# A change to a kernel

A Trainium2 kernel in raw Bass. Each change is traced through the code before it is run; then its result is given, and at the end why.

## The inputs

From the reference program:

~~~python
kernel_name = 'mk_early_fusion_embed_d1_tok_img1024_r4_af8871'
~~~

The reference program's inputs, by name, type and shape:

~~~text
x: float32 [32, 96, 96, 3]
x_txt: int32 [32, 32]
L0_tok_W_proj: float32 [256, 768]
L0_tok_b_proj: float32 [256]
L0_tok_pos_emb: float32 [36, 256]
L0_txt_weights: float32 [1026, 256]
L0_attn_W_x: float32 [512, 256]
L0_attn_b_x: float32 [512]
L0_attn_W_g: float32 [512, 256]
L0_attn_b_g: float32 [512]
L0_attn_conv_w: float32 [512, 1, 3]
L0_attn_conv_b: float32 [512]
L0_attn_A_raw: float32 [512, 16]
L0_attn_B_ssm: float32 [512, 16]
L0_attn_C_ssm: float32 [512, 16]
L0_attn_W_dt: float32 [512, 256]
L0_attn_b_dt: float32 [512]
L0_attn_W_out: float32 [256, 512]
L0_attn_b_out: float32 [256]
L0_attn_ln_g: float32 [256]
L0_attn_ln_b: float32 [256]
L0_ffn_router_w: float32 [4, 256]
L0_ffn_rn_g: float32 [256]
L0_ffn_rn_b: float32 [256]
L0_ffn_w1: float32 [4, 256, 512]
L0_ffn_ln_g: float32 [4, 512]
L0_ffn_ln_b: float32 [4, 512]
L0_ffn_w2: float32 [4, 512, 256]
L0_ffn_on_g: float32 [256]
L0_ffn_on_b: float32 [256]
~~~

## The kernel

This version passes the check below. Parts that the changes do not touch are left out, as marked.

~~~python
from contextlib import ExitStack
import concourse.bass as bass
from concourse import mybir
F32 = mybir.dt.float32
F32R = mybir.dt.float32r
I32 = mybir.dt.int32
ALU = mybir.AluOpType
ACT = mybir.ActivationFunctionType
AX = mybir.AxisListType.X
P = 128
def build_kernel(nc, ins, out):
    B, IMG, _, CH = ins["x"].shape
    LT = ins["x_txt"].shape[1]
    D, PD = ins["L0_tok_W_proj"].shape
    PS = 16
    HP = IMG // PS
    LI = HP * HP
    L = LI + LT
    H, S = ins["L0_attn_A_raw"].shape
    E, _, HF = ins["L0_ffn_w1"].shape
    N = L * B
    NT = N // P
    TPT = P // B
    NTI = LI // TPT
    DC, HC = D // P, H // P
    EPS = 1e-5
    BLOCKS = [(n, min(512, N - n)) for n in range(0, N, 512)]
    NB = len(BLOCKS)
    GB = B // 2
    ROWS = GB * HP
    CK = PD // P
    KT = CK // 2
    PWC = PS * CH
    NH0 = NT - NTI
    QN, QH = 16, H // HC // 16
    QC = QH * HC
    stack = ExitStack()
    with stack:
        def sb(name, shape, dt=F32):
            return stack.enter_context(nc.sbuf_tensor(name, shape, dt))
        sems = {}
        def sem(name):
            if name not in sems:
                sems[name] = stack.enter_context(nc.semaphore(name))
            return sems[name]
        ident = sb("ident", [P, P])
        vec = sb("vec", [P, 52])
        cw = sb("cw", [P, HC, 3])
        rowid = sb("rowid", [P, 1])
        mv0 = sb("mv0", [P, NT, 2])
        sd0 = sb("sd0", [P, NT])
        rs0 = sb("rs0", [P, NT])
        nmr0 = sb("nmr0", [P, NT])
        bst = sb("bst", [P, 6])
        bst1 = sb("bst1", [P, 2, 6])
        bst2 = sb("bst2", [P, 2, 6])
        bst3 = sb("bst3", [P, 2, 6])
        mv1 = sb("mv1", [P, NT, 2])
        sd1 = sb("sd1", [P, NT])
        rs1 = sb("rs1", [P, NT])
        mv2 = sb("mv2", [P, NT, 2])
        sd2 = sb("sd2", [P, NT])
        rs2 = sb("rs2", [P, NT])
        v2n = sb("v2n", [P, NT])
        rs2r = sb("rs2r", [P, NT])
        ones_b = sb("ones_b", [B, LT + 2])
        mv3 = sb("mv3", [P, NT, 2])
        sd3 = sb("sd3", [P, NT])
        rs3 = sb("rs3", [P, NT])
        epsc = sb("epsc", [P, 1])
        onec = sb("onec", [P, 1])
        dts = sb("dts", [P, HC, NB])
        dt1 = sb("dt1", [P, HC])
        dtc = sb("dtc", [P, HC])
        rwT = sb("rwT", [P, DC, E])
        rg = sb("rg", [P, DC, E])
        rg_hl = sb("rg_hl", [P, DC, 2, E], F32R)
        cbc = sb("cbc", [P, E])
        bout_b = sb("bout_b", [P, D])
        lng_b = sb("lng_b", [P, D])
        lnb_b = sb("lnb_b", [P, D])
        ong_b = sb("ong_b", [P, D])
        onb_b = sb("onb_b", [P, D])
        varE = sb("varE", [P, NT, E])
        stdE = sb("stdE", [P, NT, E])
        s3 = sb("s3", [P, 2, 3, E], F32R)
        lg = sb("lg", [P, NT, E])
        gx = sb("gx", [P, NT, E])
        rank = sb("rank", [P, NT, E])
# ... lines 90 to 98 left out
        base = (nc.sbuf_base + 63) // 64 * 64
        def at(name, shape, offset, dt=F32):
            return nc.alloc_sbuf_tensor_at(name, shape, dt, offset=offset)
        def size(*shape):
            n = 4
            for s in shape:
                n *= s
            return (n + 63) // 64 * 64
        def place(start, end, *wanted):
            got = []
            for name, shape, *dt in wanted:
                got.append(at(name, shape, start, *dt))
                start += size(*shape[1:])
            assert start <= end, (wanted[-1][0], start, end)
            return got
        R1 = base
        R2 = R1 + 2 * size(DC, N)
        R3 = R2 + 6 * size(DC, H)
        R4 = R3 + size(5 * N + 4 * B)
        R5 = R4 + size(H * B)
        R6 = R5 + 3 * size(L * QC)
        R7 = R6 + size(2, D) + size(D)
        TOP = nc.sbuf_usable_end
        xT_hi, xT_lo = place(R1, R2, ("xT_hi", [P, DC, N], F32R), ("xT_lo", [P, DC, N], F32R))
        y = at("y", [P, H // HC, L], R1)
        WT = place(R2, R3, *[(f"WT{w}_{v}", [P, DC, H], F32R) for w in ("dt", "x", "g") for v in ("hi", "lo")])
        WT = [WT[0:2], WT[2:4], WT[4:6]]
        w1c, gfb = place(R2, R3, ("w1c", [P, E, DC, HF]), ("gfb", [P, E, HF]))
        h0r, xb, r1, x2s, yT_hi, acc = place(R2, R2 + size(E, DC, HF), ("h0r", [P, 2, D]), ("xb", [P, 2, D]),
                                          ("r1", [P, 2, D]), ("x2s", [P, 2, D]), ("yT_hi", [P, 2, HC, P], F32R), ("acc", [P, 2, 2, D]))
        (w1p,) = place(R3 + size(E, DC, HF), R4, ("w1p", [P, E, DC, HF]))
        (Bst,) = place(R2 + size(E, DC, HF), R3, ("Bst", [P, E, HF], F32R))
        (XI,) = place(R3, R4, ("XI", [ROWS, 2, HP, PD]))
        ur, hb, gb0 = place(R3, R4, ("ur", [P, 2, N + 2 * B]), ("hb", [P, 2, N]), ("gb0", [P, N]))
        w1g_hi, w1g_lo, x2T_hi, x2T_lo, stdT = place(
            R3, R4, ("w1g_hi", [P, E, DC, HF], F32R), ("w1g_lo", [P, E, DC, HF], F32R),
            ("x2T_hi", [P, 2, DC, 2 * P], F32R), ("x2T_lo", [P, 2, DC, 2 * P], F32R), ("stdT", [P, 2, 2 * P], F32R))
        patchT, WpT, Wpr, Wr0, Wr1, Wr2, posD = place(
            R4, R5, ("patchT", [P, CK, LI, B]), ("WpT", [P, CK, D]), ("Wpr", [P, DC, PD]), ("Wr0", [P, HC, D]),
            ("Wr1", [P, HC, D]), ("Wr2", [P, HC, D]), ("posD", [B, LT, B]))
        Wr = [Wr0, Wr1, Wr2]
        spt, spj = place(R4, R5, ("spt", [P, 4, 512]), ("spj", [P, 2, 512]))
        (U2,) = place(R4, R5, ("U2", [L, HC, H // HC, B]))
        w2_hi, w2_lo, hid_hi, hid_lo, G_hi, G_lo = place(
            R4, R5, ("w2_hi", [P, E, HC, D], F32R), ("w2_lo", [P, E, HC, D], F32R),
            ("hid_hi", [P, 2, HC, 2 * P], F32R), ("hid_lo", [P, 2, HC, 2 * P], F32R),
            ("G_hi", [P, DC, E * D], F32R), ("G_lo", [P, DC, E * D], F32R))
        w2raw = at("w2raw", [P, E, HC, D], R4 + size(E, HC, D))
        w1cT = place(R4 + 2 * size(E, HC, D), R5, *[(f"w1cT{e}", [P, HC, D]) for e in range(E)])
        OH, tabl, posb, bpb, sel, h0s, xs, tok, tf, zrow = place(
            R5, R6, ("OH", [LT + 2, LT * B]), ("tabl", [LT + 2, D]), ("posb", [LI, D]), ("bpb", [LI, D]),
            ("sel", [LI, LI, B]), ("h0s", [P, NH0, D]), ("xs", [P, 2, D]), ("tok", [B, LT], I32), ("tf", [B, 8, LT]),
            ("zrow", [QN, (L - 1) * QC // 4]))
        Eb, gb1 = place(R5, R6, ("Eb", [P, HC, L, S]), ("gb1", [P, N]))
        gb = [gb0, gb1]
        Tb = place(R5, R6, *[(f"Tb{i}", [L, L, QC]) for i in range(3)])
        h1, Wo_hi, Wo_lo = place(R5, R6, ("h1", [P, NT, D]), ("Wo_hi", [P, HC, D], F32R), ("Wo_lo", [P, HC, D], F32R))
        zjunk, rwt = place(R6, TOP, ("zjunk", [P, 2, D]), ("rwt", [E, D]))
        (Kk,) = place(R6, TOP, ("Kk", [P, HC, L]))
        (kt,) = place(R6, TOP, ("kt", [L, QN, HC, QH]))
        lb12, lbr = place(R3 + 2 * size(E, DC, HF), R4, ("lb12", [3 * E, HF]), ("lbr", [3 * E, HF], F32R))
        (Wor0,) = place(R3 + 2 * size(E, DC, HF) + 2 * size(2, DC, 2 * P), R4, ("Wor0", [P, H]))
        (Wor1,) = place(R6, TOP, ("Wor1", [P, H]))
        Wor = [Wor0, Wor1]
        vec_rows, araw, bcs, amat, atmp, adt, wmix, winv, kio = place(
            R7, TOP, ("vec_rows", [52, P]), ("araw", [P, HC, S]), ("bcs", [P, 2, HC, S]), ("amat", [P, HC, S]),
            ("atmp", [P, HC, S]), ("adt", [P, HC, S]), ("wmix", [P, HC, S]), ("winv", [P, HC, S]), ("kio", [P, L]))
        (yT_lo,) = place(R7, TOP, ("yT_lo", [P, HC, P], F32R))
        h0d = nc.dram_tensor("h0_spill", [NT, P, D], F32).ap()
        kpd = nc.dram_tensor("ssm_kernels", [QN, 2 * L - 1, QC], F32).ap()
        bank = [stack.enter_context(nc.psum_tensor(f"bank{i}", [P, 512], F32)) for i in range(8)]
        x = ins["x"]
        img = x.rearrange("(g b) (hp py) w c -> g (b hp) py (w c)", g=2, py=PS)
        w_dram = [ins[n].rearrange("(c p) d -> p c d", p=P) for n in ("L0_attn_W_dt", "L0_attn_W_x", "L0_attn_W_g")]
        def rows(name):
            a = ins[name]
            while len(a.shape) > 1:
                a = a.rearrange("a b -> (a b)")
            return a.rearrange("(r p) -> r p", p=P)
        def vecs(name):
            first = 0
            for n in VECS:
                count = rows(n).shape[0]
                if n == name:
                    return first, count
                first += count
        VECS = ["L0_attn_b_x", "L0_attn_b_g", "L0_attn_b_dt", "L0_attn_conv_b", "L0_ffn_rn_g", "L0_ffn_rn_b"]
        NV = sum(rows(n).shape[0] for n in VECS)
        bx0, bg0, bdt0, cb0, rng0, rnb0 = (vecs(n)[0] for n in VECS)
        state = lambda n: ins[n].rearrange("(c p) s -> p c s", p=P)
        TILE_ORDER = list(range(NTI, NT)) + list(range(NTI))
        BLOCK_ORDER = [3, 4, 0, 1, 2]
        H0_OUT = [(0, NH0), (NH0, NH0 + 3), (NH0 + 3, NH0 + 6), (NH0 + 6, NT)]
        def ready_tiles(nb):
            t0, t1 = BLOCKS[nb][0] // P, (BLOCKS[nb][0] + BLOCKS[nb][1]) // P
            return 1 + max(TILE_ORDER.index(t) for t in range(t0, t1))
        PREP = [("pos", 0), ("pos", 1), ("vec",)] + [("wp", c) for c in range(0, CK, 2)]
        IMAGES = [("img", half, g, wp) for g in range(2) for wp in range(HP) for half in range(2)]
        WEIGHTS = [("w", w, dc) for w in range(3) for dc in range(DC)]
        A_RING = PREP + IMAGES + WEIGHTS
        LAST_IMAGES = (len(PREP) + len(IMAGES) - 2, len(PREP) + len(IMAGES) - 1)
        def a_reader(q):
            kind = A_RING[q][0]
            if kind == "img":
                return "act" if q % 2 else "dve"
            return "act" if kind == "wp" else "dve"
        def a_read(q):
            who = a_reader(q)
            return who, sum(a_reader(k) == who for k in range(q + 1))
        A_STEPS = [("ring", q) for q in range(len(PREP))]
        ahead = list(range(len(PREP), len(A_RING)))
        for k in range(NT + 3):
            A_STEPS += [(f"a{s + 1}", TILE_ORDER[k - s]) for s in (3, 2, 1, 0) if 0 <= k - s < NT]
            count = 3 if k < NH0 else 1
            A_STEPS += [("ring", q) for q in ahead[:count]]
            ahead = ahead[count:]
            if k in (NT, NT + 1):
                A_STEPS.append(("dt", k - NT))
        assert not ahead
        FB = [list(range(i, min(i + 2, NT))) for i in range(0, NT, 2)]
        PAIR0 = {1: 0, 2: 3, 3: 5}
        EXPERTS = [("hid", 0, 0), ("hid", 0, 1), ("hid", 1, 0), ("hid", 1, 1), ("w2", 0), ("hid", 2, 0), ("hid", 2, 1),
                   ("w2", 1), ("hid", 3, 0), ("hid", 3, 1), ("w2", 2), ("w2", 3)]
        BESIDE = [["x2"], [], ["x2T0", "x2T1"], ["z00"], ["z10"], ["z01"], ["z11"], ["std", "+yT0"],
# ... lines 223 to 236 left out
        PROLOGUE = {(-2, 7): [("gram", 0)], (-2, 8): [("gram", 1)], (-2, 9): [("gram", 2)], (-2, 10): [("gram", 3)],
                    (-1, 2): [("w2split", 0)], (0, 3): [("w2split", 1)]}
        F_STEPS = []
# ... lines 240 to 249 left out
        AUX = [s for s in F_STEPS if s[0] in ("yT", "out", "x2T", "z0", "z1", "stdT", "gram")]
        C_STEPS = [("proj", 0), ("proj", 1), ("turn", 0), ("proj", 2), ("turn", 1), ("proj", 3), ("kernels",), ("turn", 2),
                   ("turn", 3)]
        KERNEL_SUMS = {("turn", 0): [0], ("turn", 1): [1, 2], (3, 1): [3]}
        MIX_LAG = 3
        def reached(nb, lag):
            n0, w = BLOCKS[nb]
            return max(0, n0 - lag * B), (N if nb == NB - 1 else n0 + w - lag * B)
        C_RING = []
# ... lines 259 to 263 left out
        def c_reader(q):
            if C_RING[q][0] != "uT":
                return "dve"
            _, j, k = C_RING[q]
            return "act" if (k < 3, True, k % 2 == 0, k % 2 == 0)[j] else "dve"
        def c_read(q):
            who = c_reader(q)
            return who, sum(c_reader(k) == who for k in range(q + 1))
        G_RING = [("rw",), ("cbc",), ("wo", 0), ("wo", 1)] + [("w1T", e, k) for e in range(E) for k in range(2)]
        BEHIND = {15: [0], 19: [1], 29: [2, 3]}
        GRAM = [(0, 0, 1.0), (1, 0, 2.0), (1, P, 1.0)]
        AUX = G_RING + AUX
        AUX_READ = {"yT": "aux_read_dve", "stdT": "aux_read_act", "out": "aux_read_dve", "x2T": "logits",
                    "z0": "aux_read_dve", "z1": "aux_read_dve", "gram": "aux_read_dve", "rw": "aux_read_dve",
                    "cbc": "aux_read_dve", "wo": "aux_read_dve"}
        def reader(job):
            if job[0] == "w1T":
                return ("aux_read_act", "aux_read_dve")[job[2]]
            return AUX_READ[job[0]]
        def aux_read(q):
            name = reader(AUX[q])
            return name, sum(reader(j) == name for j in AUX[:q + 1])
        def hid_job(b, e, k):
            return (b * E + e) * 2 + k
        def store(eng, i):
            if i < 0:
                return
            eng.wait_ge(sem("result"), i + 1)
            src = acc[:, i // 2 % 2, i % 2, :]
            eng.dma_start(out[:, TPT * i:TPT * (i + 1), :].rearrange("b t d -> t b d"), src).then_inc(
                sem(f"out_stored{i % 4}"), 16)
        def h0_out(eng):
            for n in range(len(H0_OUT)):
                eng.wait_ge(sem(f"h0_stored{n}"), 32 if n == len(H0_OUT) - 1 else 16)
        def split3(pe, out_ap, a_hi, a_lo, b_hi, b_lo, start, stop):
            pe.matmul(out_ap, a_hi, b_hi, start=start, stop=False)
            pe.matmul(out_ap, a_hi, b_lo, start=False, stop=False)
            return pe.matmul(out_ap, a_lo, b_hi, start=False, stop=stop)
        def copy_b(act, o, i, bias):
            return act.activation(o, i, ACT.Identity, bias=bias)
        def log1p(act, q):
            w = BLOCKS[BLOCK_ORDER[q // HC]][1]
            act.wait_ge(sem("dt_exp"), q + 1)
            act.activation(spt[:, q % 4, 0:w], spt[:, q % 4, 0:w], ACT.Ln, bias=onec[:]).then_inc(sem("dt_ln"), 1)
        def patches(ps, half, g, wp):
            dst = patchT[:].rearrange("p c (hp wp) b -> p c hp wp b", wp=HP)[
                :, half * KT:(half + 1) * KT, :, wp, g * GB:(g + 1) * GB]
            return dst, ps[:, 0:KT * ROWS].rearrange("p (k b hp) -> p k hp b", k=KT, hp=HP)
        def mix(dve, c):
            j, (a, b) = c // NB, reached(c % NB, 2)
            dve.wait_ge(sem("gated"), c + 1)
            h = hb[:, j % 2, a:b]
            dve.tensor_tensor(h, h, ur[:, j % 2, B + a:B + b], ALU.add).then_inc(sem("mixed"), 1)
        def turned(eng, j, who, behind=()):
            for k in range(B // 4):
# ... lines 319 to 322 left out
                dst = U2[:, j, :, 4 * k:4 * k + 4]
                src = bank[4 + q % 4][0:L, :].rearrange("p (b h) -> p h b", b=4)
                ins_ = (eng.activation(dst, src, ACT.Identity) if who == "act" else eng.tensor_copy(dst, src))
                ins_.then_inc(sem(f"c_read_{who}"), 1)
                for c in behind[:1]:
                    mix(eng, c)
                behind = behind[1:]
            for c in behind:
                mix(eng, c)
        Z_ORDER = [s for s in F_STEPS if s[0] in ("z0", "z1")]
        def z_count(kind, i):
            return Z_ORDER.index((kind, i)) + 1
        def var_count(kind, i):
            return 2 * z_count(kind, i)
        def spread(a, w):
            return a.rearrange("p (t o) -> p t o", o=1).broadcast_to([P, w, E])
        block = stack.enter_context(nc.Block())
        @block.sync
        def _(sp):
            sp.dma_start(tok[:], ins["x_txt"]).then_inc(sem("tok_in"), 16)
            at_row = 0
            for n in VECS:
                a = rows(n)
                sp.dma_start(vec_rows[at_row:at_row + a.shape[0], :], a).then_inc(sem("vecs_in"), 16)
                at_row += a.shape[0]
            sp.dma_start(tabl[:], ins["L0_txt_weights"][0:LT + 2, :]).then_inc(sem("table_in"), 16)
            for g in range(2):
                for wp in range(HP):
                    sp.dma_start(XI[:, g, wp].rearrange("p (y k) -> p y k", k=PWC),
                                 img[g][:, :, wp * PWC:(wp + 1) * PWC]).then_inc(sem(f"img_in{g}{wp // 2}"), 16)
            for w in range(3):
                sp.dma_start(Wr[w][:], w_dram[w]).then_inc(sem(f"w_in{w}"), 16)
            for n, (m0, m1) in enumerate(H0_OUT):
                sp.wait_ge(sem("h0_copied"), m1)
                t0 = TILE_ORDER[m0]
                if m0 % NH0 + m1 - m0 <= NH0:
                    sp.dma_start(h0d[t0:t0 + m1 - m0].rearrange("t p d -> p t d"),
                                 h0s[:, m0 % NH0:m0 % NH0 + m1 - m0, :]).then_inc(sem(f"h0_stored{n}"), 16)
                else:
                    cut = NH0 - m0 % NH0
                    sp.dma_start(h0d[t0:t0 + cut].rearrange("t p d -> p t d"),
                                 h0s[:, m0 % NH0:, :]).then_inc(sem(f"h0_stored{n}"), 16)
                    sp.dma_start(h0d[t0 + cut:t0 + m1 - m0].rearrange("t p d -> p t d"),
                                 h0s[:, 0:m1 - m0 - cut, :]).then_inc(sem(f"h0_stored{n}"), 16)
                if n == 0:
                    for k in range(2):
                        sp.dma_start(bcs[:, k], state(("L0_attn_B_ssm", "L0_attn_C_ssm")[k])).then_inc(sem("bcs_in"), 16)
                    sp.dma_start(cw[:], ins["L0_attn_conv_w"].rearrange("(c p) o k -> p c (o k)", p=P)).then_inc(
                        sem("cw_in"), 16)
                    for t, name in ((bout_b, "L0_attn_b_out"), (lng_b, "L0_attn_ln_g"), (lnb_b, "L0_attn_ln_b"),
                                    (ong_b, "L0_ffn_on_g"), (onb_b, "L0_ffn_on_b")):
                        sp.dma_start(t[:], ins[name].partition_broadcast(P)).then_inc(sem("rows_in"), 16)
                    sp.wait_ge(sem("zrow"), 1)
                    for k in range(4):
                        part = (L - 1) * QC // 4
                        sp.dma_start(kpd.rearrange("q k c -> q (k c)")[:, L * QC + k * part:L * QC + (k + 1) * part],
                                     zrow[:]).then_inc(sem("zrow_stored"), 16)
            sp.wait_ge(sem("kt_ready"), 1)
            sp.wait_ge(sem("zrow_stored"), 64)
            sp.dma_start(kpd[:, 0:L, :].rearrange("q k c -> k q c"),
                         kt[:].rearrange("k q j h -> k q (j h)")).then_inc(sem("kernels_stored"), 16)
            sp.wait_ge(sem("kernels_stored"), 16)
            sp.dma_start(rwt[:], ins["L0_ffn_router_w"]).then_inc(sem("router_in"), 16)
            for q in range(QN):
                if q == 0:
                    sp.wait_ge(sem("kernel_sum"), HC)
                if q == 2:
                    sp.wait_ge(sem("gated"), HC * NB)
                if q >= 3:
                    sp.wait_ge(sem("ssm_mm"), 2 * (q - 2))
                src = bass.AP(kpd.tensor, kpd.offset + q * (2 * L - 1) * QC, [[QC, L], [1, L * QC]])
                sp.dma_start(Tb[q % 3][:].rearrange("s t c -> s (t c)"), src).then_inc(sem(f"toep_in{q % 3}"), 16)
                if q == 2:
                    sp.wait_ge(sem("g_mm"), HC * NB)
                if 2 <= q < 2 + E:
                    sp.dma_start(w1c[:, q - 2], ins["L0_ffn_w1"][q - 2].rearrange("(c p) h -> p c h", p=P)).then_inc(
                        sem("w1_in"), 16)
                if q == 2 + E:
                    sp.dma_start(gfb[:], ins["L0_ffn_ln_g"].partition_broadcast(P)).then_inc(sem("gfb_in"), 16)
                    sp.wait_ge(sem("c_ps"), len(C_RING))
                    for n in range(3):
                        sp.dma_start(lb12[n * E:(n + 1) * E, :], ins["L0_ffn_ln_b"]).then_inc(sem("lb_in"), 16)
                if q == QN - 4:
                    sp.wait_ge(sem("g_ps"), 2)
                    for c in range(DC):
                        sp.dma_start(Wor[c][:], ins["L0_attn_W_out"][c * P:(c + 1) * P, :]).then_inc(sem("wo_in"), 16)
            sp.wait_ge(sem("ssm_mm"), 2 * QN)
            sp.dma_start(w2raw[:], ins["L0_ffn_w2"].rearrange("e (c p) d -> p e c d", p=P)).then_inc(sem("w2_in"), 16)
            sp.wait_ge(sem("g_ps"), len(G_RING))
            sp.wait_ge(sem("w1g_mult"), DC)
            h0_out(sp)
            for i in range(NT):
                if i >= 2:
                    sp.wait_ge(sem("h1"), i - 1)
                sp.dma_start(h0r[:, i % 2, :], h0d[i]).then_inc(sem(f"h0_back{i % 2}"), 16)
                store(sp, i - 6)
            for i in range(NT - 6, NT):
                store(sp, i)
            for k in range(4):
                sp.wait_ge(sem(f"out_stored{k}"), 16 * len(range(k, NT, 4)))
        @block.gpsimd
        def _(pool):
            pool.memset(ident[:], 0.0).then_inc(sem("ident0"), 1)
            pool.wait_ge(sem("ident0"), 1)
            pool.affine_select(out=ident[:], in_=ident[:], compare_op=ALU.not_equal, fill=1.0, base=0,
                               pattern=[[-1, P]], channel_multiplier=1).then_inc(sem("ident"), 1)
            pool.iota(rowid[:], pattern=[[0, 1]], base=0, channel_multiplier=1,
                      allow_small_or_imprecise_dtypes=True).then_inc(sem("consts"), 1)
            pool.iota(tf[:, 7, :], pattern=[[1, LT]], base=0, channel_multiplier=0,
                      allow_small_or_imprecise_dtypes=True).then_inc(sem("consts"), 1)
            pool.memset(zrow[:], 0.0).then_inc(sem("zrow"), 1)
            pool.memset(epsc[:], EPS).then_inc(sem("consts"), 1)
            pool.memset(onec[:], 1.0).then_inc(sem("consts"), 1)
            pool.iota(kio[:], pattern=[[-1, L]], base=L - 1, channel_multiplier=0,
                      allow_small_or_imprecise_dtypes=True).then_inc(sem("consts"), 1)
            pool.iota(eid[:], pattern=[[1, E]], base=0, channel_multiplier=0,
                      allow_small_or_imprecise_dtypes=True).then_inc(sem("consts"), 1)
            pool.memset(m12[:], 0.0).then_inc(sem("m12"), 1)
            for n in range(3):
                pool.wait_ge(sem("m12"), n + 1)
                pool.affine_select(out=m12[:], in_=m12[:], compare_op=ALU.not_equal, fill=1.0, base=-E * n,
                                   pattern=[[-1, E]], channel_multiplier=1).then_inc(sem("m12"), 1)
            pool.memset(mA[:], 1.0).then_inc(sem("mAB"), 1)
# ... lines 446 to 472 left out
            def link(ins_):
                linked[0] += 1
                ins_.then_inc(sem("pool_link"), 1)
                pool.wait_ge(sem("pool_link"), linked[0])
            def row_inputs(i):
                pool.wait_ge(sem(f"h0_back{i % 2}"), 16 * (i // 2 + 1))
                pool.wait_ge(sem("nmr0"), 1)
                if i >= 2:
                    pool.wait_ge(sem("r1"), i - 1)
                pool.tensor_scalar(xb[:, i % 2, :], h0r[:, i % 2, :], rs0[:, i:i + 1], nmr0[:, i:i + 1],
                                   ALU.mult, ALU.add).then_inc(sem("xb0"), 1)
                pool.wait_ge(sem("xb0"), i + 1)
                pool.wait_ge(sem("rows_in"), 80)
                pool.tensor_tensor(xb[:, i % 2, :], xb[:, i % 2, :], bout_b[:], ALU.add).then_inc(sem("xb"), 1)
                pool.tensor_tensor(h0r[:, i % 2, :], h0r[:, i % 2, :], lnb_b[:], ALU.add).then_inc(sem("h0b"), 1)
            row_inputs(0)
            for kind, *rest in F_STEPS:
# ... lines 490 to 524 left out
                elif kind == "fin2":
                    for n, t in enumerate(FB[i]):
# ... lines 527 to 530 left out
                        pool.tensor_tensor(a, a, h1[:, t, :], ALU.add).then_inc(sem("result"), 1)
        @block.tensor
        def _(pe):
            def project_dt(q):
# ... lines 535 to 549 left out
            for step in A_STEPS:
                if step[0] == "ring":
# ... lines 552 to 560 left out
                    elif kind == "pos":
                        pe.wait_ge(sem("pos_spread"), 2)
                        k = rest[0]
                        mm = pe.matmul(ps[0:LT + 2, :], ones_b[:, 0:LT + 2],
                                       posD[:].rearrange("p j b -> p (j b)")[:, k * 512:(k + 1) * 512],
                                       start=True, stop=True)
                    elif kind == "wp":
                        pe.wait_ge(sem("wp_in"), 16)
# ... lines 569 to 585 left out
                elif step[0] == "a1":
# ... lines 587 to 591 left out
                    if i >= NTI:
                        pe.wait_ge(sem("onehot"), 2)
                        pe.wait_ge(sem("table_in"), 16)
                        mm = pe.matmul(ps, OH[:, (i - NTI) * P:(i - NTI + 1) * P], tabl[:], start=True, stop=True)
                    else:
                        pe.wait_ge(sem("posb"), 2)
# ... lines 598 to 603 left out
                        mm = pe.matmul(ps, sel[:, TPT * i:TPT * (i + 1), :].rearrange("p t b -> p (t b)"), posb[:],
                                       start=False, stop=True)
                    mm.then_inc(sem("h0_ps"), 1)
                elif step[0] == "a4":
# ... lines 608 to 641 left out
                        pe.wait_ge(sem("kernel_sum"), HC)
# ... lines 643 to 652 left out
                    mm.then_inc(sem("c_ps"), 1)
                    ring += 1
            pe.wait_ge(sem("ur"), HC * NB)
            pe.wait_ge(sem("gate"), HC * NB)
            for q in (len(C_RING) - 2, len(C_RING) - 1):
                who, n = c_read(q)
                pe.wait_ge(sem(f"c_read_{who}"), n)
            aux = 0
            def aux_bank():
                nonlocal aux
                if aux >= 4:
                    name, n = aux_read(aux - 4)
                    pe.wait_ge(sem(name), n)
                aux += 1
                return bank[4 + (aux - 1) % 4]
            def weights(q):
                kind, *rest = G_RING[q]
                ps = aux_bank()
                if kind == "wo":
                    pe.wait_ge(sem("wo_in"), 32)
                    for j in range(2):
                        for c in range(DC):
                            h0_ = (2 * rest[0] + j) * P
                            mm = pe.transpose(ps[:, j * D + c * P:j * D + (c + 1) * P], Wor[c][:, h0_:h0_ + P], ident[:])
                elif kind == "rw":
                    pe.wait_ge(sem("router_in"), 16)
                    for dc in range(DC):
                        mm = pe.transpose(ps[:, dc * E:(dc + 1) * E], rwt[:, dc * P:(dc + 1) * P], ident[0:E, 0:E])
                elif kind == "cbc":
                    pe.wait_ge(sem("rnb_spread"), DC)
                    pe.wait_ge(sem("rwT"), 1)
                    for dc in range(DC):
                        mm = pe.matmul(ps[:, 0:E], zjunk[:, 0, dc * P:(dc + 1) * P], rwT[:, dc, :], start=(dc == 0),
                                       stop=(dc == DC - 1))
                else:
                    e, k = rest
                    pe.wait_ge(sem("w1_centred"), E * DC)
                    for hc in range(2):
                        for dc in range(DC):
                            c0 = (2 * k + hc) * P
                            mm = pe.transpose(ps[:, hc * D + dc * P:hc * D + (dc + 1) * P], w1c[:, e, dc, c0:c0 + P],
                                              ident[:])
                mm.then_inc(sem("g_ps"), 1)
            for v in range(2 * QN):
                q = v // 2
                pe.wait_ge(sem(f"toep_in{q % 3}"), 16 * (q // 3 + 1))
                if v >= 4:
                    pe.wait_ge(sem("y_dve" if v % 2 else "y_act"), (v - 4) // 2 + 1)
                for k in range(4):
                    hq = 4 * v + k
                    for j in range(HC):
                        mm = pe.matmul(bank[v % 4][j * B:(j + 1) * B, k * L:(k + 1) * L], U2[:, j, hq, :],
                                       Tb[q % 3][:, :, j * QH + hq % QH], start=True, stop=True)
                mm.then_inc(sem("ssm_mm"), 1)
                for q in BEHIND.get(v, []):
                    weights(q)
            for q in range(4, len(G_RING)):
                weights(q)
            for kind, *rest in F_STEPS:
                i = rest[0]
                if kind == "yT":
                    ps = aux_bank()
                    if i == 0:
                        pe.wait_ge(sem("y_act"), QN)
                        pe.wait_ge(sem("y_dve"), QN)
                    for tt in range(TPT):
                        mm = pe.transpose(ps[:, tt * P:(tt + 1) * P], y[:, :, L - 1 - (TPT * i + tt)], ident[:])
                    mm.then_inc(sem("yT_ps"), 1)
                elif kind == "out":
                    ps = aux_bank()
                    pe.wait_ge(sem("yT"), i + 1)
                    for j in range(HC):
                        mm = split3(pe, ps[:, 0:D], yT_hi[:, i % 2, j, :], yT_lo[:, j, :], Wo_hi[:, j, :],
                                    Wo_lo[:, j, :], j == 0, j == HC - 1)
                    mm.then_inc(sem("out_mm"), 1)
                elif kind == "x2T":
                    ps = aux_bank()
                    pe.wait_ge(sem("x2"), i + 1)
                    for dc in range(DC):
                        mm = pe.transpose(ps[:, dc * P:(dc + 1) * P], x2s[:, i % 2, dc * P:(dc + 1) * P], ident[:])
                    mm.then_inc(sem("x2T_ps"), 1)
                elif kind == "gram":
                    ps = aux_bank()
                    if i == 0:
                        for q in (len(G_RING) - 2, len(G_RING) - 1):
                            pe.wait_ge(sem(aux_read(q)[0]), aux_read(q)[1])
                    for dc in range(DC):
                        w = (dc + 1) * P
                        for hc in range(HC):
                            mm = pe.matmul(ps[:, dc * D:dc * D + w], w1cT[i][:, hc, dc * P:(dc + 1) * P],
                                           w1cT[i][:, hc, 0:w], start=(hc == 0), stop=(hc == HC - 1))
                    mm.then_inc(sem("gram_mm"), 1)
                elif kind in ("z0", "z1"):
                    pe.wait_ge(sem("x2T"), i + 1)
                    tok_ = slice(i % 2 * P, (i % 2 + 1) * P)
                    hi, lo = x2T_hi[:, i // 2 % 2, :, tok_], x2T_lo[:, i // 2 % 2, :, tok_]
                    ps = aux_bank()
                    pl = bank[4 + AUX.index(("x2T", i)) % 4][:, D:D + 2 * E]
                    if kind == "z0":
                        pe.wait_ge(sem("router_split"), 2)
                    if i == 0:
                        pe.wait_ge(sem("G_lo"), len(GRAM) * E)
                    cols = slice(0, 512) if kind == "z0" else slice(512, 1024)
                    own = lambda a: a.rearrange("p (e k d) -> p e k d", e=2, k=DC)[:, :, 0, :]
                    for dc in (1, 0):
# ... lines 758 to 775 left out
                elif kind == "hid":
# ... lines 777 to 784 left out
                    for hc in (2 * k, 2 * k + 1):
                        ps = bank[q % 2][:, (hc % 2) * 2 * P:(hc % 2) * 2 * P + w]
                        hs = slice(hc * P, (hc + 1) * P)
                        for dc in range(DC):
                            split3(pe, ps, w1g_hi[:, e, dc, hs], w1g_lo[:, e, dc, hs], x2T_hi[:, b % 2, dc, 0:w],
                                   x2T_lo[:, b % 2, dc, 0:w], dc == 0, False)
                        mm = pe.matmul(ps, Bst[:, e, hs], stdT[:, b % 2, 0:w], start=False, stop=True)
                    mm.then_inc(sem("hid_mm"), 1)
                elif kind == "w2":
# ... lines 794 to 810 left out
        def _(act):
# ... lines 812 to 815 left out
            def copy(o, i):
                return act.activation(o, i, ACT.Identity)
# ... lines 818 to 865 left out
            for step in C_STEPS:
# ... lines 867 to 894 left out
                if step == ("turn", 0):
                    act.wait_ge(sem("adt"), 1)
                    act.activation(wmix[:], adt[:], ACT.Exp).then_inc(sem("a_d"), 1)
                    for j in range(HC):
                        act.wait_ge(sem("exponent"), j + 1)
                        act.activation(Eb[:, j], Eb[:, j], ACT.Exp).then_inc(sem("powers"), 1)
            for v in range(0, 2 * QN, 2):
                act.wait_ge(sem("ssm_mm"), v + 1)
                copy(y[:, 4 * v:4 * v + 4, :].rearrange("p k t -> p (k t)"), bank[v % 4][:, 0:4 * L]).then_inc(
# ... lines 904 to 908 left out
            for q in range(2, len(G_RING)):
                kind, *rest = G_RING[q]
                ps = bank[4 + q % 4]
                if kind == "wo":
                    act.wait_ge(sem("g_ps"), q + 1)
                    act.wait_ge(sem("ssm_mm"), 2 * QN - 2)
                    j = 2 * rest[0]
                    copy(Wo_hi[:, j:j + 2, :].rearrange("p j d -> p (j d)"), ps[:]).then_inc(sem("Wo_hi"), 1)
# ... lines 917 to 992 left out
        def _(dve):
            linked = [0]
            def link(ins_):
                linked[0] += 1
                ins_.then_inc(sem("dve_link"), 1)
                dve.wait_ge(sem("dve_link"), linked[0])
            def mark(ins_):
                linked[0] += 1
                ins_.then_inc(sem("dve_link"), 1)
                return linked[0]
            def need(n):
                dve.wait_ge(sem("dve_link"), n)
            def signal(ins_, name, n):
                ins_.then_inc(sem(name), 1)
                dve.wait_ge(sem(name), n)
# ... lines 1008 to 1089 left out
            dve.wait_ge(sem("a_ln"), 1)
            link(dve.tensor_tensor(amat[:], araw[:], atmp[:], ALU.max))
            link(dve.tensor_scalar(amat[:], amat[:], -1.0, None, ALU.mult))
            dve.wait_ge(sem("dt_read"), HC * NB)
            link(dve.reduce_sum(dt1[:], dts[:], AX))
            link(dve.tensor_scalar(dtc[:], dt1[:], 1.0 / N, 0.001, ALU.mult, ALU.max))
            link(dve.tensor_scalar(dt1[:], dtc[:], 2.0, None, ALU.min))
            dve.tensor_tensor(adt[:], amat[:], dt1[:].rearrange("p (c o) -> p c o", o=1).broadcast_to([P, HC, S]),
                              ALU.mult).then_inc(sem("adt"), 1)
            dve.wait_ge(sem("x"), NT)
            dve.scalar_tensor_tensor(nmr0[:], mv0[:, :, 0], -1.0, rs0[:], ALU.mult, ALU.mult).then_inc(sem("nmr0"), 1)
            dve.wait_ge(sem("a_ps"), len(A_RING))
            for k in range(2):
                dve.memset(ur[:, k].rearrange("p (a c) -> p a c", c=B)[:, ::N // B + 1, :], 0.0).then_inc(
                    sem("ur_pads"), 1)
            def kernel_sum(j):
                if j == 0:
                    link(dve.tensor_scalar(winv[:], amat[:], 1e-6, None, ALU.add))
                    link(dve.reciprocal(winv[:], winv[:]))
                    dve.wait_ge(sem("a_d"), 1)
                    link(dve.scalar_tensor_tensor(wmix[:], wmix[:], 1.0, winv[:], ALU.subtract, ALU.mult))
                    dve.wait_ge(sem("bcs_in"), 32)
                    link(dve.tensor_tensor(wmix[:], wmix[:], bcs[:, 0], ALU.mult))
                    link(dve.tensor_tensor(wmix[:], wmix[:], bcs[:, 1], ALU.mult))
                dve.wait_ge(sem("powers"), j + 1)
                signal(dve.tensor_tensor(Eb[:, j], Eb[:, j],
                                         wmix[:, j].rearrange("p (o s) -> p o s", o=1).broadcast_to([P, L, S]),
                                         ALU.mult), "power_w", j + 1)
                dve.reduce_sum(Kk[:, j, :], Eb[:, j], AX).then_inc(sem("kernel_sum"), 1)
            for step in C_STEPS:
                if step[0] == "proj":
                    j = step[1]
                    for nb in range(NB):
                        c, (a, b) = j * NB + nb, reached(nb, 1)
                        dve.wait_ge(sem("h_init"), c + 1)
                        if nb == NB - 1:
                            dve.wait_ge(sem("ur_pads"), 2)
                        u, h = ur[:, j % 2], hb[:, j % 2, a:b]
                        link(dve.scalar_tensor_tensor(h, u[:, a:b], cw[:, j, 0:1], h, ALU.mult, ALU.add))
                        dve.scalar_tensor_tensor(h, u[:, 2 * B + a:2 * B + b], cw[:, j, 2:3], h, ALU.mult, ALU.add
                                                 ).then_inc(sem("conv"), 1)
                        for k in KERNEL_SUMS.get((j, nb), []):
                            kernel_sum(k)
                        if c >= MIX_LAG:
                            mix(dve, c - MIX_LAG)
                elif step[0] == "turn":
                    last = range(HC * NB - MIX_LAG, HC * NB) if step[1] == HC - 2 else ()
                    turned(dve, step[1], "dve", last)
                    for k in KERNEL_SUMS.get(step, []):
                        kernel_sum(k)
                else:
                    q = C_RING.index(("kT",))
                    dve.wait_ge(sem("c_ps"), q + 1)
                    dve.tensor_copy(kt[:].rearrange("k q j h -> k j q h"),
                                    bank[4 + q % 4][0:L, :].rearrange("k (j q h) -> k j q h", j=HC, h=QH)).then_inc(
                                        sem("kt_ready"), 1)
                    dve.wait_ge(sem("kt_ready"), 1)
                    dve.sem_inc(sem("c_read_dve"), 1)
            for v in range(1, 2 * QN, 2):
                dve.wait_ge(sem("ssm_mm"), v + 1)
                dve.tensor_copy(y[:, 4 * v:4 * v + 4, :].rearrange("p k t -> p (k t)"), bank[v % 4][:, 0:4 * L]).then_inc(
                    sem("y_dve"), 1)
                if v == 9:
                    dve.wait_ge(sem("w1_in"), 16 * E)
                    link(dve.reduce_sum(w1m[:], w1c[:].rearrange("p e c h -> p (e c) h"), AX))
                    link(dve.tensor_scalar(w1m[:], w1m[:], -1.0 / HF, None, ALU.mult))
                if v in (11, 13, 15, 17):
                    e = (v - 11) // 2
                    for dc in range(DC):
                        k = e * DC + dc
                        dve.tensor_scalar(w1c[:, e, dc, :], w1c[:, e, dc, :], w1m[:, k:k + 1], None, ALU.add).then_inc(
                            sem("w1_centred"), 1)
                if v == 17:
                    q = 0
                    dve.wait_ge(sem("g_ps"), q + 1)
                    signal(dve.tensor_copy(rwT[:].rearrange("p c e -> p (c e)"), bank[4 + q][:, 0:DC * E]), "rwT", 1)
                    dve.sem_inc(sem("aux_read_dve"), 1)
                    for dc in range(DC):
                        dve.tensor_copy(zjunk[:, 0, dc * P:(dc + 1) * P],
                                        vec[:, rnb0 + dc:rnb0 + dc + 1].broadcast_to([P, P])).then_inc(
                                            sem("rnb_spread"), 1)
                        link(dve.tensor_scalar(rg[:, dc, :], rwT[:, dc, :], vec[:, rng0 + dc:rng0 + dc + 1], None,
                                               ALU.mult))
                    signal(dve.tensor_copy(rg_hl[:, :, 0, :], rg[:]), "router_split", 1)
                    dve.tensor_tensor(rg_hl[:, :, 1, :], rg[:], rg_hl[:, :, 0, :].bitcast(F32), ALU.subtract).then_inc(
                        sem("router_split"), 1)
                if v in (19, 21):
                    dc = (v - 19) // 2
                    if dc == 0:
                        dve.wait_ge(sem("gfb_in"), 16)
                        dve.wait_ge(sem("w1_centred"), E * DC)
                    dve.tensor_tensor(w1p[:, :, dc, :], w1c[:, :, dc, :], gfb[:], ALU.mult).then_inc(sem("w1g_mult"), 1)
                if v == 23:
                    q = 1
                    dve.wait_ge(sem("g_ps"), q + 1)
                    dve.tensor_copy(cbc[:], bank[4 + q][:, 0:E]).then_inc(sem("aux_read_dve"), 1)
                if v in (25, 27):
                    dc = (v - 25) // 2
                    dve.wait_ge(sem("w1g_hi"), dc + 1)
                    dve.tensor_tensor(w1g_lo[:, :, dc, :], w1p[:, :, dc, :], w1g_hi[:, :, dc, :].bitcast(F32),
                                      ALU.subtract).then_inc(sem("w1g_split"), 1)
                if v == 29:
                    dve.wait_ge(sem("lb_in"), 48)
                    dve.wait_ge(sem("std_zero"), 1)
                    dve.wait_ge(sem("mAB"), 4)
                    dve.wait_ge(sem("m12"), 4)
# ... lines 1196 to 1384 left out
def kernel(**inputs):
# ... lines 1386 to 1390 left out
    for name, value in inputs.items():
        a = _np.ascontiguousarray(value)
        arrays[f"in_{name}_dram"] = a
        ins[name] = nc.dram_tensor(f"in_{name}_dram", a.shape, mybir.dt.from_np(a.dtype), kind="ExternalInput").ap()
    batch, seq = inputs["x"].shape[0], 36 + inputs["x_txt"].shape[1]
    out = nc.dram_tensor("out_0_dram", (batch, seq, inputs["L0_tok_W_proj"].shape[0]), F32, kind="ExternalOutput").ap()
# ... lines 1397 to 1400 left out
~~~

## The check

Each version is built for the chip and then run in the instruction-level simulator with its race detector on. The run must end, and the outputs must be finite and agree with the reference within bounds. A version can fail by a data race, a semaphore race, a deadlock, NaN or inf, wrong values, a read of memory that it has not written, or a refusal by the build. The simulator fills memory that was never written with NaN and refuses most reads of bytes that still belong to an earlier tile. The race detector takes semaphore waits and drains, with what follows from them, as order. Queue order serves between TensorE's matmuls and transposes, except in the row-tile case below; on another engine it does not order a compute instruction's write after an earlier compute instruction's read, whatever the distance. It also counts as data races, when nothing orders them, two engines on one PSUM bank and 32-partition quadrant, reads included; two matmuls from different row tiles of one tiling mode into one bank and quadrant; and two Pool instructions in which different Q7 cores both read or both write the same 16 partitions, the cores being counted from each operand's start partition. A wait on an engine's compute instruction covers its earlier compute instructions. Most reads of SBUF or PSUM bytes last written under another tensor's name are refused, padding included.

## Change 1, to the kernel above

~~~diff
--- before.py
+++ after.py
@@ -34,6 +34,7 @@
     NH0 = NT - NTI
     QN, QH = 16, H // HC // 16
     QC = QH * HC
+    LR = (L + 15) // 16 * 16
     stack = ExitStack()
     with stack:
         def sb(name, shape, dt=F32):
@@ -151,11 +152,11 @@
             ("zrow", [QN, (L - 1) * QC // 4]))
         Eb, gb1 = place(R5, R6, ("Eb", [P, HC, L, S]), ("gb1", [P, N]))
         gb = [gb0, gb1]
-        Tb = place(R5, R6, *[(f"Tb{i}", [L, L, QC]) for i in range(3)])
+        Tb = place(R5, R6, *[(f"Tb{i}", [LR, L, QC]) for i in range(3)])
         h1, Wo_hi, Wo_lo = place(R5, R6, ("h1", [P, NT, D]), ("Wo_hi", [P, HC, D], F32R), ("Wo_lo", [P, HC, D], F32R))
         zjunk, rwt = place(R6, TOP, ("zjunk", [P, 2, D]), ("rwt", [E, D]))
         (Kk,) = place(R6, TOP, ("Kk", [P, HC, L]))
-        (kt,) = place(R6, TOP, ("kt", [L, QN, HC, QH]))
+        (kt,) = place(R6, TOP, ("kt", [LR, QN, HC, QH]))
         lb12, lbr = place(R3 + 2 * size(E, DC, HF), R4, ("lb12", [3 * E, HF]), ("lbr", [3 * E, HF], F32R))
         (Wor0,) = place(R3 + 2 * size(E, DC, HF) + 2 * size(2, DC, 2 * P), R4, ("Wor0", [P, H]))
         (Wor1,) = place(R6, TOP, ("Wor1", [P, H]))
@@ -165,7 +166,7 @@
             ("atmp", [P, HC, S]), ("adt", [P, HC, S]), ("wmix", [P, HC, S]), ("winv", [P, HC, S]), ("kio", [P, L]))
         (yT_lo,) = place(R7, TOP, ("yT_lo", [P, HC, P], F32R))
         h0d = nc.dram_tensor("h0_spill", [NT, P, D], F32).ap()
-        kpd = nc.dram_tensor("ssm_kernels", [QN, 2 * L - 1, QC], F32).ap()
+        kpd = nc.dram_tensor("ssm_kernels", [QN, LR + L - 1, QC], F32).ap()
         bank = [stack.enter_context(nc.psum_tensor(f"bank{i}", [P, 512], F32)) for i in range(8)]
         x = ins["x"]
         img = x.rearrange("(g b) (hp py) w c -> g (b hp) py (w c)", g=2, py=PS)
@@ -375,11 +376,11 @@
                     sp.wait_ge(sem("zrow"), 1)
                     for k in range(4):
                         part = (L - 1) * QC // 4
-                        sp.dma_start(kpd.rearrange("q k c -> q (k c)")[:, L * QC + k * part:L * QC + (k + 1) * part],
+                        sp.dma_start(kpd.rearrange("q k c -> q (k c)")[:, LR * QC + k * part:LR * QC + (k + 1) * part],
                                      zrow[:]).then_inc(sem("zrow_stored"), 16)
             sp.wait_ge(sem("kt_ready"), 1)
             sp.wait_ge(sem("zrow_stored"), 64)
-            sp.dma_start(kpd[:, 0:L, :].rearrange("q k c -> k q c"),
+            sp.dma_start(kpd[:, 0:LR, :].rearrange("q k c -> k q c"),
                          kt[:].rearrange("k q j h -> k q (j h)")).then_inc(sem("kernels_stored"), 16)
             sp.wait_ge(sem("kernels_stored"), 16)
             sp.dma_start(rwt[:], ins["L0_ffn_router_w"]).then_inc(sem("router_in"), 16)
@@ -390,7 +391,7 @@
                     sp.wait_ge(sem("gated"), HC * NB)
                 if q >= 3:
                     sp.wait_ge(sem("ssm_mm"), 2 * (q - 2))
-                src = bass.AP(kpd.tensor, kpd.offset + q * (2 * L - 1) * QC, [[QC, L], [1, L * QC]])
+                src = bass.AP(kpd.tensor, kpd.offset + q * (LR + L - 1) * QC, [[QC, LR], [1, L * QC]])
                 sp.dma_start(Tb[q % 3][:].rearrange("s t c -> s (t c)"), src).then_inc(sem(f"toep_in{q % 3}"), 16)
                 if q == 2:
                     sp.wait_ge(sem("g_mm"), HC * NB)
@@ -702,7 +703,7 @@
                     hq = 4 * v + k
                     for j in range(HC):
                         mm = pe.matmul(bank[v % 4][j * B:(j + 1) * B, k * L:(k + 1) * L], U2[:, j, hq, :],
-                                       Tb[q % 3][:, :, j * QH + hq % QH], start=True, stop=True)
+                                       Tb[q % 3][0:L, :, j * QH + hq % QH], start=True, stop=True)
                 mm.then_inc(sem("ssm_mm"), 1)
                 for q in BEHIND.get(v, []):
                     weights(q)
@@ -1140,7 +1141,9 @@
                 else:
                     q = C_RING.index(("kT",))
                     dve.wait_ge(sem("c_ps"), q + 1)
-                    dve.tensor_copy(kt[:].rearrange("k q j h -> k j q h"),
+                    dve.memset(kt[L // 32 * 32:LR], 0.0).then_inc(sem("kt_pad"), 1)
+                    dve.wait_ge(sem("kt_pad"), 1)
+                    dve.tensor_copy(kt[0:L].rearrange("k q j h -> k j q h"),
                                     bank[4 + q % 4][0:L, :].rearrange("k (j q h) -> k j q h", j=HC, h=QH)).then_inc(
                                         sem("kt_ready"), 1)
                     dve.wait_ge(sem("kt_ready"), 1)
~~~

### Trace

1. Hunks in diff order.
 - `LR = (L + 15) // 16 * 16` is added.
 - `Tb0..Tb2` and `kt` gain partitions, L to LR.
 - DRAM `kpd` goes from `2 * L - 1` to `LR + L - 1` rows.
 - The four zero stores start at `LR * QC`.
 - The kernel store covers rows `0:LR` from all of `kt`.
 - The Toeplitz source AP has a new q pitch and LR rows.
 - The matmul operand becomes `Tb[q % 3][0:L, ...]`.
 - DVE gains a memset of `kt[L // 32 * 32:LR]`, a semaphore `kt_pad` with a wait, and a copy into `kt[0:L]`.

2. Sizes. `posD` holds LT*B in two 512-column pieces, so LT*B = 1024. `yT` puts TPT blocks of P into a bank, so TPT = 4, B = 32, LT = 32. LI = 36 from `36 + x_txt.shape[1]`. Hence L = 68, N = 2176, NT = 17, NB = 5 (five entries in `BLOCK_ORDER`). HC = 4 and DC = 2, so D = 256, QH = 8, QC = 32. LR = 83 // 16 * 16 = 80.

3. SBUF space. `place` uses `size(*shape[1:])`, which drops the partition dim. Tb stays 68*32*4 = 8704 bytes per partition, and kt stays 16*4*8*4 = 2048. No offset moves. The only new bytes are partitions 68..79 of the same columns.

4. DRAM layout. `kpd` is [16, 147, 32], with 4704 elements per q. Each zero part is 67*32/4 = 536 elements. The stores start at 2560, 3096, 3632 and 4168; the last ends at 4704, exactly the row end. The kernel store fills elements 0..2559. The two sets are disjoint and complete, so their mutual order does not matter, and SP has `zrow_stored` at 64 anyway.

5. Toeplitz read. Row s reads elements (s+t)*32+c for t < 68. For q = 0, row 0 ends at 2175 and row 79 ends at 79*32+2175 = 4703. For q = 7 the base is 32928 = 7*4704. For q = 15 the last element is 70560+4703 = 75263, out of 75264. There is no overrun and no spill into the next q. Both writers are complete because SP waits `zrow_stored` 64 and `kernels_stored` 16 first.

6. Do the values stay the same? The matmul takes s < 68, so s+t reaches 134. Rows 0..67 are the kernel as before. Rows 68..134 were zero from `zrow`; now 68..79 come from the kt pad and 80..134 from `zrow`, zero in both cases. The contraction is still 68 rows on both `U2[:, j, hq, :]` and `Tb[...][0:L, ...]`. Without the 0:L slice the shapes would disagree; the slice is present.

7. Who writes kt partitions 68..79 under the name kt? `dve.memset(kt[L // 32 * 32:LR], 0.0)` covers partitions 64..79, all 512 elements of each. The copy then overwrites 64..67 with kernel rows. If the memset landed after the copy, rows 64..67 would be zeroed. `kt_pad` is incremented by the memset and waited at 1 before the copy, and it has this single incrementer. The write-after-write is closed, including for the Trainium skill's VectorE page, which says the DRAIN is not a fence between DVE instructions.

8. Operand legality. The memset starts at partition 64, a quadrant start, with 16 partitions, fp32, in SBUF. The copy starts at 0 with 68 partitions, as before, from PSUM `bank[4 + q % 4][0:L, :]`. Both 4-D views of kt have 68 partitions and 4*16*8 elements.

9. Does the memset clobber `Kk`, which shares R6? Kk takes 4*68*4 = 1088 bytes from R6 on all partitions; kt takes 2048. The PE transposes of Kk into the kT bank are the last reads, and the memset stands after `dve.wait_ge(sem("c_ps"), q + 1)`. Those transposes are partly left out, but c_ps is incremented by the last instruction of the ring entry, and a wait covers earlier ones on that engine. DVE itself wrote Kk, before PE's `kernel_sum` wait. Closed by the c_ps wait.

10. Later users of kt's bytes. The DMA reading kt waits `kt_ready` 1, set by the copy, which follows the waited memset. `zjunk` is written by DVE at v = 17, after ssm_mm 18. PE reached that through `toep_in`, and SP issued those DMAs after `kernels_stored`. `Wor1` is loaded by SP at q = 12, also after that wait. `rwt` starts at R6 + 2048, past kt's end. Partitions 68..79 have the same cover as 0..67.

11. Tb partitions 68..79 against older tenants of R5..R6. Eb (S = 16) occupies 17408 bytes, exactly Tb0 and Tb1, on all 128 partitions. Its last readers are the `kernel_sum` reductions, and SP waits `kernel_sum` HC before q = 0. gb1 is 8704 bytes, exactly Tb2; SP waits `gated` at 20 before q = 2. Could an outstanding h0s store still read partitions 68..79? h0s sits at about 11776..19968 inside Eb and gb1, whose full-partition writes already had to follow those stores, and the Tb DMAs follow Eb's and gb1's readers. The extra partitions add no new pair outside that chain.

12. Slot rotation. For q = 3, SP waits ssm_mm 2, meaning v = 0 and 1 have read Tb0. For q = 15 it waits 26, meaning q = 12 is read. The earlier DMA into the slot is complete because PE waited its full `toep_in` count. Each slot has its own semaphore, still +16 per load, so PE's `16 * (q // 3 + 1)` holds; the Trainium skill's DMA page says a full 16 means all data landed, however many engines carry it.

13. Tenants after Tb. `Wo_hi` lies at R5+17408, over Tb2. ACT waits ssm_mm 30; the last Tb2 load is q = 14, whose v = 28 and 29 give 30. h1 covers Tb0 and Tb1; the lines that first write it are left out, but it spans all partitions and already needed ordering after the same DMAs, whose completion is one event for rows 0..79. Nothing reads Tb rows 68..79.

14. Deadlock. `kt_pad` is satisfied by the instruction directly before its wait. No other wait or count changed: `kt_ready` still receives one increment and `c_read_dve` one `sem_inc`. One more semaphore is allocated, and the total is not visible in full.

15. Weighing. The riskiest new access is the memset over kt 64..79, against Kk's readers and against the following copy; the c_ps wait and the `kt_pad` wait close these. Address arithmetic fits to the last element and the numbers fed to the matmul are unchanged. The forecast is a pass.

Verdict before the run: it passes the check (chance of passing: 93 in 100).

### Result

The version passed the check. It also gave the right result on a Trainium2 chip.

## Why change 1 passed

A near version failed with a data race:

~~~text
RaceCondition: Single-core race (core 0)
WRITE(kt_119) without proper synchronization with prior op READ(Kk_118) which is PE instruction #641, but this WRITE is only synchronized with PE instructions through #640.
Prior Instruction I-1959 :  PE Matmult wait:S[kernel_sum]>=4 out=[dt.float32@bank4_set:[[512, 68], [1, 128]]] in=[dt.float32@ident_set:[[128, 128], [1, 128]], dt.float32@Kk_118_set:[[272, 128], [1, 68]]] start_tensor_calc=True stop_tensor_calc=True is_transpose=True tile_size=(128, 128) tile_position=(0, 0) 
Current Instruction I-7239 : DVE Memset out=[dt.float32@kt_119_set+32768:[[512, 16], [1, 512]]] mode=Const constant=0  update:S[kt_pad]++1
~~~

From that version to this one:

~~~diff
--- before.py
+++ after.py
@@ -1141,7 +1141,7 @@
                 else:
                     q = C_RING.index(("kT",))
+                    dve.wait_ge(sem("c_ps"), q + 1)
                     dve.memset(kt[L // 32 * 32:LR], 0.0).then_inc(sem("kt_pad"), 1)
                     dve.wait_ge(sem("kt_pad"), 1)
-                    dve.wait_ge(sem("c_ps"), q + 1)
                     dve.tensor_copy(kt[0:L].rearrange("k q j h -> k j q h"),
                                     bank[4 + q % 4][0:L, :].rearrange("k (j q h) -> k j q h", j=HC, h=QH)).then_inc(
~~~

The weakest place is the added `dve.memset(kt[L // 32 * 32:LR], 0.0)`. `kt` and `Kk` are both placed at `R6`: 2048 and 1088 bytes per partition. The memset covers partitions 64..79, and the PE transposes read `Kk` on all 128 partitions, so it would overwrite their input.

The deciding rule comes from the check's description: semaphore waits make order, and a wait on an engine's compute instruction covers its earlier compute instructions. Here `dve.wait_ge(sem("c_ps"), q + 1)` stands before the memset. The last PE instruction of the ring entry increments `c_ps`, so all reads of `Kk` have finished.

The near version issued the memset and its `kt_pad` wait before that `c_ps` wait. Its message names the pair: PE #641, a transpose reading `Kk_118`, and the DVE Memset of `kt_119` at element 32768 = 64 * 512, 16 partitions. DVE was synchronized only through PE #640. The `kt_pad` wait orders the memset before the copy, but says nothing about PE. In the kernel before the change, the copy was the first write to `kt` and already stood behind the `c_ps` wait.

The near version on a chip: not run.

The trace in hindsight. The forecast was right, and step 9 decided it: it asked whether the memset clobbers `Kk` and closed this with the `c_ps` wait, exactly the order the near version lacks. The message confirms its 4*68 = 272 elements per `Kk` row.

One slip: step 8 says "Both 4-D views of kt"; one view is of kt, the other of `bank[4 + q % 4]`.

The sums of steps 4, 5, 12 and 13 recount correctly. For step 11's "S = 16", the space for `Eb` allows at most 16. Step 9 leaned on partly left-out transposes, one of which the message now shows, and step 13 on left-out writes of `h1`. The pass settles the semaphore total of step 14 and, for the simulator, the `h1` order.

To carry over. When a padding memset is added to a tensor that shares its SBUF address with another engine's input, check that the wait covering that input's last read stands before the memset, not merely before the copy that follows.
